# A change to a kernel

A Trainium2 kernel in Tile. Each change is traced through the code before it is run; then its result is given, and at the end why.

## The inputs

The reference program's inputs, by name, type and shape:

~~~text
r_token_idx: int32 [16384, 32]
r_mh1_idx: int32 [16384, 20]
r_mh2_idx: int32 [16384, 20]
r_mh3_idx: int32 [16384, 20]
r_oh1_idx: int32 [16384]
r_oh2_idx: int32 [16384]
r_oh3_idx: int32 [16384]
r_oh4_idx: int32 [16384]
L0_rec_word_emb: float32 [50000, 300]
L0_rec_emb_mh1: float32 [1000, 64]
L0_rec_emb_mh2: float32 [5000, 64]
L0_rec_emb_mh3: float32 [10000, 64]
L0_rec_emb_oh1: float32 [100, 64]
L0_rec_emb_oh2: float32 [50, 64]
L0_rec_emb_oh3: float32 [20, 64]
L0_rec_emb_oh4: float32 [1000, 64]
L0_rec_wide_mh1: float32 [1000, 1]
L0_rec_wide_mh2: float32 [5000, 1]
L0_rec_wide_mh3: float32 [10000, 1]
L0_rec_wide_oh1: float32 [100, 1]
L0_rec_wide_oh2: float32 [50, 1]
L0_rec_wide_oh3: float32 [20, 1]
L0_rec_wide_oh4: float32 [1000, 1]
L0_rec_W1: float32 [748, 1024]
L0_rec_b1: float32 [1024]
L0_rec_W2: float32 [1024, 512]
L0_rec_b2: float32 [512]
L0_rec_W3: float32 [512, 256]
L0_rec_b3: float32 [256]
L0_rec_Wd: float32 [256, 1]
L0_rec_bd: float32 [1]
~~~

## The kernel

This version passes the check below.

~~~python
from contextlib import ExitStack
import concourse.bass as bass
import concourse.tile as tile
from concourse import mybir
from concourse.masks import make_identity
from concourse._compat import with_exitstack
F32 = mybir.dt.float32
BF16 = mybir.dt.bfloat16
FP8 = mybir.dt.float8e3
I32 = mybir.dt.int32
U32 = mybir.dt.uint32
AF = mybir.ActivationFunctionType
ALU = mybir.AluOpType
AX = mybir.AxisListType
P = 128
N_TOK, TOK_D = 32, 300
N_MH, EMB = 20, 64
ROW = EMB + 1
D1, D2, D3 = 1024, 512, 256
TOK_GROUP = 2
TOK_LAG = 3
BLOCK = 512
HALF = P // 2
N_SMALL = 3 * N_MH + 4
ONEHOT = 6
STEPS = -(-HALF // ONEHOT)
LULL = 12
SMALL = ("o4", "e1", "e2", "e3", "o1", "o2", "o3")
WIDE_IN_FRONT = ("mh1", "mh3", "oh2")
G_COLS = TOK_D + 7 * ROW
IDX_MH = N_TOK
IDX_COLS = N_TOK + N_SMALL
@with_exitstack
def kernel_body(
    ctx: ExitStack,
    tc: tile.TileContext,
    idx: bass.AP,
    word: bass.AP,
    mh1: bass.AP,
    mh2: bass.AP,
    mh3: bass.AP,
    oh1: bass.AP,
    oh2: bass.AP,
    oh3: bass.AP,
    oh4: bass.AP,
    w1: bass.AP,
    b1: bass.AP,
    w2: bass.AP,
    b2: bass.AP,
    w3: bass.AP,
    b3: bass.AP,
    wd: bass.AP,
    bd: bass.AP,
    out: bass.AP,
):
    nc = tc.nc
    B = out.shape[0]
    NSUB = BLOCK // P
    M1, M2, M3 = D1 // P, D2 // P, D3 // P
    tables = {"o4": oh4, "e1": mh1, "e2": mh2, "e3": mh3, "o1": oh1, "o2": oh2, "o3": oh3}
    slices, n_h = {}, 0
    for f in SMALL:
        n = -(-tables[f].shape[0] // P)
        slices[f] = (n_h, n_h + n)
        n_h += n
    tokp = ctx.enter_context(tc.tile_pool(name="tok", bufs=2 * TOK_LAG))
    const = ctx.enter_context(tc.tile_pool(name="const", bufs=1))
    idxp = ctx.enter_context(tc.tile_pool(name="idx", bufs=2))
    keyp = ctx.enter_context(tc.tile_pool(name="keys", bufs=1))
    scp = ctx.enter_context(tc.tile_pool(name="sc", bufs=2))
    ohp = ctx.enter_context(tc.tile_pool(name="onehot", bufs=2))
    cp = ctx.enter_context(tc.tile_pool(name="counts", bufs=2))
    gp = ctx.enter_context(tc.tile_pool(name="g", bufs=NSUB + 1))
    wp = ctx.enter_context(tc.tile_pool(name="wide", bufs=2 * NSUB))
    xp = ctx.enter_context(tc.tile_pool(name="x", bufs=1))
    ps_h = ctx.enter_context(tc.tile_pool(name="ps_h", bufs=2, space=bass.MemoryType.PSUM))
    ps_c = ctx.enter_context(tc.tile_pool(name="ps_c", bufs=1, space=bass.MemoryType.PSUM))
    ps_g = ctx.enter_context(tc.tile_pool(name="ps_g", bufs=2, space=bass.MemoryType.PSUM))
    chunk_rows = [
        [(0, 128)],
        [(128, 256)],
        [(256, 300), (684, 748)],
        [(300, 428)],
        [(428, 556)],
        [(556, 684)],
    ]
    chunk_k = [sum(b - a for a, b in rows) for rows in chunk_rows]
    NK = len(chunk_rows)
    ident = const.tile([P, P], F32, name="ident")
    make_identity(nc, ident)
    ident_bf = const.tile([P, P], BF16, name="ident_bf")
    nc.vector.tensor_copy(ident_bf, ident)
    scale = const.tile([P, NK], F32, name="scale")
    nc.vector.memset(scale, 1.0)
    nc.vector.memset(scale[:, 0:2], 1.0 / N_TOK)
    nc.vector.memset(scale[0 : TOK_D - 256, 2:3], 1.0 / N_TOK)
    nc.vector.memset(scale[:, 3:4], 1.0 / N_MH)
    nc.vector.memset(scale[0:EMB, 4:5], 1.0 / N_MH)
    iota_i = const.tile([P, n_h], I32, name="iota_i")
    nc.gpsimd.iota(iota_i, pattern=[[1, n_h]], base=0, channel_multiplier=0)
    iota = const.tile([P, n_h], BF16, name="iota")
    nc.vector.tensor_copy(iota, iota_i)
    first = const.tile([P, 2, N_SMALL], I32, name="first")
    lookups = [("e1", N_MH), ("e2", N_MH), ("e3", N_MH), ("o1", 1), ("o2", 1), ("o3", 1), ("o4", 1)]
    at = 0
    for f, n in lookups:
        nc.vector.memset(first[:, :, at : at + n], slices[f][0])
        at += n
    terms = const.tile([P, n_h, 3 * ROW], BF16, name="terms")
    PART, CHUNK = n_h // 3, n_h // 6
    def load_tables(part0, tag):
        raw = xp.tile([P, PART, ROW], F32, name="raw", tag=tag)
        for f in SMALL:
            table, (h0, h1) = tables[f], slices[f]
            full, rest = divmod(table.shape[0], P)
            a, b = max(h0, part0), min(h0 + full, part0 + PART)
            if a < b:
                nc.sync.dma_start(
                    out=raw[:, a - part0 : b - part0, :],
                    in_=table[(a - h0) * P : (b - h0) * P, :].rearrange("(h p) d -> p h d", p=P),
                )
            if rest and part0 <= h0 + full < part0 + PART:
                nc.vector.memset(raw[:, h0 + full - part0, :], 0.0)
                nc.sync.dma_start(out=raw[0:rest, h0 + full - part0, :], in_=table[full * P :, :])
        return raw
    def convert_tables():
        tags = ("even", "odd")
        raws = [load_tables(k * PART, tags[k]) for k in range(2)]
        yield
        for part in range(n_h // PART):
            raw = raws[part]
            for a in range(0, PART, CHUNK):
                rows = raw[:, a : a + CHUNK, :]
                for c in range(3):
                    at = part * PART + a
                    term = terms[:, at : at + CHUNK, c * ROW : (c + 1) * ROW]
                    scale = 2.0 if c == 0 else 1.0
                    nc.scalar.activation(term, rows, AF.Copy, scale=scale)
                    if c < 2:
                        nc.vector.scalar_tensor_tensor(
                            rows, rows, scale, term, op0=ALU.mult, op1=ALU.subtract
                        )
                yield
            if part + 2 < n_h // PART:
                raws.append(load_tables((part + 2) * PART, tags[part % 2]))
    w1_sb = const.tile([P, NK, D1], F32, name="w1_sb")
    w2_sb = const.tile([P, M1, D2], F32, name="w2_sb")
    w3_sb = const.tile([P, M2, D3], F32, name="w3_sb")
    wd_sb = const.tile([P, M3], F32, name="wd_sb")
    b1_sb = const.tile([P, M1], F32, name="b1_sb")
    b2_sb = const.tile([P, M2], F32, name="b2_sb")
    b3_sb = const.tile([P, M3], F32, name="b3_sb")
    bd_sb = const.tile([1, 1], F32, name="bd_sb")
    def load_weights():
        for k, rows in enumerate(chunk_rows):
            at = 0
            for a, b in rows:
                nc.sync.dma_start(out=w1_sb[at : at + b - a, k, :], in_=w1[a:b, :])
                at += b - a
        nc.sync.dma_start(out=w2_sb, in_=w2.rearrange("(k p) m -> p k m", p=P))
        nc.sync.dma_start(out=w3_sb, in_=w3.rearrange("(k p) m -> p k m", p=P))
        for sb, dram in ((wd_sb, wd), (b1_sb, b1), (b2_sb, b2), (b3_sb, b3), (bd_sb, bd)):
            nc.sync.dma_start(out=sb, in_=dram)
    under_way = []
    def add_up(rows, g, first):
        a, b, n = rows[:, 0:TOK_D], rows[:, TOK_D : 2 * TOK_D], TOK_D
        if first:
            nc.vector.tensor_add(g[:, 0:n], a, b)
        else:
            nc.vector.tensor_add(a, a, b)
            nc.vector.tensor_add(g[:, 0:n], g[:, 0:n], a)
    def tokens(g, it):
        for q in range(N_TOK // TOK_GROUP):
            rows = tokp.tile([P, TOK_GROUP * TOK_D], F32, name="tok_rows")
            for t in range(TOK_GROUP):
                j = q * TOK_GROUP + t
                nc.gpsimd.indirect_dma_start(
                    out=rows[:, t * TOK_D : (t + 1) * TOK_D],
                    out_offset=None,
                    in_=word,
                    in_offset=bass.IndirectOffsetOnAxis(ap=it[:, j : j + 1], axis=0),
                )
            under_way.append((rows, g, q))
            if len(under_way) > TOK_LAG:
                rows, to, old_q = under_way.pop(0)
                add_up(rows, to, old_q == 0)
            yield 1
    def last_tokens():
        for rows, g, q in under_way:
            add_up(rows, g, q == 0)
    def load_indices(blk):
        b0 = blk * BLOCK
        it = idxp.tile([P, NSUB, N_TOK], I32, name="it")
        nc.sync.dma_start(
            out=it, in_=idx[b0 : b0 + BLOCK, 0:N_TOK].rearrange("(s p) c -> p s c", p=P)
        )
        ix = keyp.tile([P, NSUB // 2, 2, N_SMALL], I32, name="ix")
        for s in range(NSUB):
            nc.sync.dma_start(
                out=ix[(s % 2) * HALF : (s % 2 + 1) * HALF, s // 2],
                in_=idx[b0 + s * P : b0 + (s + 1) * P, IDX_MH:IDX_COLS].rearrange(
                    "(f p) c -> p f c", p=HALF
                ),
            )
        return it, ix
    def lookup_keys(ix):
        pairs = NSUB // 2
        low = keyp.tile([P, pairs, 2, N_SMALL], I32, name="low")
        nc.vector.tensor_single_scalar(low, ix, P - 1, op=ALU.bitwise_and)
        nc.vector.tensor_single_scalar(ix, ix, 7, op=ALU.logical_shift_right)
        keys = keyp.tile([P, pairs, 2, 2 * N_SMALL], BF16, name="keys")
        for r in range(pairs):
            view = keys[:, r].rearrange("p w (f c) -> p w f c", f=2)
            nc.vector.tensor_copy(view[:, 0], low[:, r])
            nc.vector.tensor_add(view[:, 1], ix[:, r], first)
        pk = ps_h.tile([P, pairs, 2, P], BF16, name="pk", tag="ph")
        for r in range(pairs):
            for w in range(2):
                nc.tensor.transpose(pk[:, r, w, :], keys[:, r, w, :], ident_bf)
        sc = scp.tile([P, pairs, 2, 2, HALF, 2], BF16, name="sc")
        n = pairs * 2 * P
        nc.vector.tensor_copy(
            sc.rearrange("p r w t b d -> p (r w t b) d"),
            pk.rearrange("p r w b -> p (r w b)").unsqueeze(2).to_broadcast([P, n, 2]),
        )
        return sc
    def one_hots(sc, s, i):
        b = i * ONEHOT
        rows = min(ONEHOT, HALF - b)
        row1 = ohp.tile([P, ONEHOT, P], BF16, name="row1")
        slice1 = ohp.tile([P, ONEHOT, n_h], BF16, name="slice1")
        for w, (one, n) in enumerate(((row1, P), (slice1, n_h))):
            shape = [P, rows, n // 2, 2]
            nc.vector.tensor_tensor(
                one[:, 0:rows, :].rearrange("p i (n d) -> p i n d", d=2),
                iota[:, 0:n].rearrange("p (n d) -> p n d", d=2).unsqueeze(1).to_broadcast(shape),
                sc[:, s // 2, w, s % 2, b : b + rows, :].unsqueeze(2).to_broadcast(shape),
                ALU.is_equal,
            )
        return row1, slice1
    def counts(cnt, hot, i):
        b = i * ONEHOT
        rows = min(ONEHOT, HALF - b)
        n = rows // 2
        pc = ps_c.tile([P, 2, 2, 512], F32, name="pc")
        for k in range(rows):
            for f in range(2):
                half = slice(f * HALF, (f + 1) * HALF)
                at = k % n * n_h
                nc.tensor.matmul(
                    pc[:, f, k // n, at : at + n_h],
                    hot[0][half, k, :],
                    hot[1][half, k, :],
                    start=True,
                    stop=True,
                )
        nc.scalar.activation(
            cnt[:, :, b : b + rows, :].rearrange("l f (g k) h -> l f g (k h)", g=2),
            pc[:, :, :, 0 : n * n_h],
            AF.Copy,
            scale=0.5,
            saturate=True,
        )
    def small_sums(g, cnt):
        by_slice = cnt.rearrange("l f p h -> l (f p) h")
        for i in (0, 2, 6, 4):
            pair = SMALL[i : i + 2]
            pg = ps_g.tile([P, 2, 3 * ROW], F32, name="pg")
            for j, f in enumerate(pair):
                h0, h1 = slices[f]
                for h in range(h0, h1):
                    nc.tensor.matmul(
                        pg[:, j, :], by_slice[:, :, h], terms[:, h, :], start=(h == h0), stop=(h == h1 - 1)
                    )
                    if h < h1 - 1:
                        yield 1
            at = TOK_D + i * ROW
            n = len(pair)
            nc.vector.tensor_reduce(
                g[:, at : at + n * ROW].rearrange("p (f d) -> p f d", f=n),
                pg[:, 0:n, :].rearrange("p f (c d) -> p f d c", c=3),
                AX.X,
                ALU.add,
            )
            yield n if i != 6 else n + LULL
    def wide_term(g):
        wide = wp.tile([P, 1], F32, name="wide")
        at = TOK_D + EMB
        nc.vector.tensor_reduce(
            wide,
            g[:, at : at + 6 * ROW].rearrange("p (c d) -> p c d", d=2 * ROW)[:, :, 0:2],
            AX.XY,
            ALU.add,
        )
        nc.vector.tensor_add(wide, wide, g[:, G_COLS - 1 : G_COLS])
        return wide
    def chunk(g, k):
        if k < 2:
            return g[:, k * P : (k + 1) * P]
        if k == 2:
            return g[:, 2 * P : TOK_D + EMB]
        at = TOK_D + (1 + 2 * (k - 3)) * ROW + 1
        return g[:, at : at + 2 * EMB]
    def transposed(gs):
        n = len(gs) * P
        x = xp.tile([P, NK, BLOCK], F32, name="x", tag="even")
        for k in range(NK):
            kk = chunk_k[k]
            pt = ps_h.tile([P, BLOCK], F32, name="pt", tag="ph")
            for s, g in enumerate(gs):
                nc.tensor.transpose(pt[:kk, s * P : (s + 1) * P], chunk(g, k), ident)
            nc.vector.tensor_scalar(
                x[:kk, k, 0:n], pt[:kk, 0:n], scale[:kk, k : k + 1], None, ALU.mult
            )
        return x
    def layer(dst, weights, bias, src, kks, n_out, n):
        for m in range(n_out):
            ph = ps_h.tile([P, BLOCK], F32, name="ph", tag="ph")
            for k, kk in enumerate(kks):
                nc.tensor.matmul(
                    ph[:, 0:n],
                    weights[:kk, k, m * P : (m + 1) * P],
                    src[:kk, k, 0:n],
                    start=(k == 0),
                    stop=(k == len(kks) - 1),
                )
                if k < len(kks) - 1:
                    yield 1
            nc.scalar.activation(dst[:, m, 0:n], ph[:, 0:n], AF.Relu, bias=bias[:, m : m + 1])
            yield 1
    def mlp(b0, x, wides):
        n = len(wides) * P
        h1 = xp.tile([P, M1, BLOCK], F32, name="h1", tag="odd")
        yield from layer(h1, w1_sb, b1_sb, x, chunk_k, M1, n)
        h2 = xp.tile([P, M2, BLOCK], F32, name="h2", tag="even")
        yield from layer(h2, w2_sb, b2_sb, h1, [P] * M1, M2, n)
        h3 = xp.tile([P, M3 + 1, BLOCK], F32, name="h3", tag="odd")
        yield from layer(h3, w3_sb, b3_sb, h2, [P] * M2, M3, n)
        po = ps_h.tile([1, BLOCK], F32, name="po", tag="ph")
        for k in range(M3):
            nc.tensor.matmul(
                po[:, 0:n], wd_sb[:, k : k + 1], h3[:, k, 0:n], start=(k == 0), stop=False
            )
        for s, wide in enumerate(wides):
            nc.tensor.matmul(
                po[:, s * P : (s + 1) * P], wide, ident, start=False, stop=(s == len(wides) - 1)
            )
        y = h3[0:1, M3, 0:n]
        nc.scalar.activation(y, po[:, 0:n], AF.Sigmoid, bias=bd_sb)
        nc.sync.dma_start(out=out[b0 : b0 + n, :].rearrange("n o -> o n"), in_=y)
        yield M3
    class Paced:
        def __init__(self, gen, size, n):
            self.gen, self.size, self.n = gen, size, n
            self.done = self.part = 0
        def go(self):
            self.part += 1
            while self.done * self.n < self.size * self.part:
                work = next(self.gen, None)
                if work is None:
                    return
                self.done += work
        def finish(self):
            for _ in self.gen:
                pass
    tiles = B // P
    mlp_size = NK * M1 + M1 * M2 + M2 * M3 + M3
    ctx.enter_context(tc.manual_schedule())
    sizes = [NSUB] * (tiles // NSUB - 1) + [NSUB - 2, 1, 1]
    it, ix = load_indices(0)
    tables_on_chip = convert_tables()
    next(tables_on_chip)
    sc = lookup_keys(ix)
    hot = one_hots(sc, 0, 0)
    gs, wides, layers, before, b0 = [], [], None, None, 0
    for t in range(tiles + 1):
        s = t % NSUB
        sums = None
        if before:
            sums = Paced(small_sums(*before), n_h + LULL, STEPS)
        if t < tiles:
            if s == 0 and t:
                it, sc = next_it, next_sc
            g = gp.tile([P, G_COLS], F32, name="g")
            cnt = cp.tile([P, 2, HALF, n_h], FP8, name="cnt", tag="counts")
            toks = Paced(tokens(g, it[:, s, :].bitcast(U32)), N_TOK // TOK_GROUP, STEPS)
        else:
            last_tokens()
        for i in range(STEPS):
            if t < tiles:
                hot_now = hot
                if s == 1 and i == 0 and t + NSUB < tiles:
                    next_it, ix = load_indices(t // NSUB + 1)
                if s == 2 and i == 0 and t + NSUB < tiles + 1:
                    next_sc = lookup_keys(ix)
                if i < STEPS - 1:
                    hot = one_hots(sc, s, i + 1)
                elif t + 1 < tiles:
                    hot = one_hots(next_sc if s == NSUB - 1 else sc, (s + 1) % NSUB, 0)
                counts(cnt, hot_now, i)
                if t == 0 and i % 3:
                    next(tables_on_chip, None)
                if t == 0 and i == STEPS - 1:
                    load_weights()
                toks.go()
            if sums:
                sums.go()
            if layers:
                layers.go()
        if before:
            sums.finish()
            gs.append(before[0])
            wides.append(wide_term(before[0]))
        before = (g, cnt) if t < tiles else None
        if t == 0:
            for _ in tables_on_chip:
                pass
        if len(gs) == sizes[0]:
            if layers:
                layers.finish()
            steps = STEPS * (sizes[1] if len(sizes) > 1 else 1)
            layers = Paced(mlp(b0, transposed(gs), wides), mlp_size, steps)
            b0 += len(gs) * P
            gs, wides, sizes = [], [], sizes[1:]
    layers.finish()
def kernel(**inputs):
    import numpy as np
    import concourse.bacc as bacc
    from concourse.bass_utils import run_bass_kernel_spmd
    a = {k: np.asarray(v) for k, v in inputs.items()}
    def w(name):
        return a["L0_rec_" + name]
    batch = a["r_token_idx"].shape[0]
    indices = [a["r_token_idx"], a["r_mh1_idx"], a["r_mh2_idx"], a["r_mh3_idx"]]
    indices += [a[f"r_oh{i}_idx"][:, None] for i in (1, 2, 3, 4)]
    laid = {"idx": np.concatenate(indices, axis=1), "word_emb": w("word_emb")}
    for t in ("mh1", "mh2", "mh3", "oh1", "oh2", "oh3", "oh4"):
        row = [w("emb_" + t), w("wide_" + t)]
        laid[t] = np.concatenate(row[::-1] if t in WIDE_IN_FRONT else row, axis=1)
    for i in (1, 2, 3):
        laid[f"W{i}"] = w(f"W{i}")
        laid[f"b{i}"] = w(f"b{i}").reshape(-1, P).T
    laid["Wd"] = w("Wd").reshape(-1, P).T
    laid["bd"] = w("bd").reshape(1, 1)
    nc = bacc.Bacc("TRN2", target_bir_lowering=False, num_devices=1)
    arrays, args = {}, []
    for name, x in laid.items():
        x = np.ascontiguousarray(x)
        arrays[f"in_{name}_dram"] = x
        args.append(
            nc.dram_tensor(
                f"in_{name}_dram", x.shape, mybir.dt.from_np(x.dtype), kind="ExternalInput"
            ).ap()
        )
    args.append(nc.dram_tensor("out_0_dram", (batch, 1), F32, kind="ExternalOutput").ap())
    with tile.TileContext(nc) as tc:
        kernel_body(tc, *args)
    r = run_bass_kernel_spmd(nc, [arrays], core_ids=[0])
    return r.results[0]["out_0_dram"]
~~~

## The check

Each version is built for the chip and then run in the instruction-level simulator with its race detector on. The run must end, and the outputs must be finite and agree with the reference within bounds. A version can fail by a data race, a semaphore race, a deadlock, NaN or inf, wrong values, a read of memory that it has not written, or a refusal by the build. The simulator fills memory that was never written with NaN and refuses most reads of bytes that still belong to an earlier tile. Tile gives a tile its slot at its first write; tiles of one tag take their slots in the order in which the code first writes them, while other ready work may be reordered; a deadlock over slots is found when the kernel is built. The race detector takes semaphore waits and drains, with what follows from them, as order. Queue order serves between TensorE's matmuls and transposes, except in the row-tile case below; on another engine it does not order a compute instruction's write after an earlier compute instruction's read, whatever the distance. It also counts as data races, when nothing orders them, two engines on one PSUM bank and 32-partition quadrant, reads included; two matmuls from different row tiles of one tiling mode into one bank and quadrant; and two Pool instructions in which different Q7 cores both read or both write the same 16 partitions, the cores being counted from each operand's start partition. A wait on an engine's compute instruction covers its earlier compute instructions. Most reads of SBUF or PSUM bytes last written under another tensor's name are refused, padding included.

## Change 1, to the kernel above

~~~diff
--- before.py
+++ after.py
@@ -25,6 +25,7 @@
 ONEHOT = 6
 STEPS = -(-HALF // ONEHOT)
 LULL = 12
+CHUNK_WORK = 2
 SMALL = ("o4", "e1", "e2", "e3", "o1", "o2", "o3")
 WIDE_IN_FRONT = ("mh1", "mh3", "oh2")
 G_COLS = TOK_D + 7 * ROW
@@ -213,6 +214,9 @@
             view = keys[:, r].rearrange("p w (f c) -> p w f c", f=2)
             nc.vector.tensor_copy(view[:, 0], low[:, r])
             nc.vector.tensor_add(view[:, 1], ix[:, r], first)
+        return keys
+    def key_columns(keys):
+        pairs = NSUB // 2
         pk = ps_h.tile([P, pairs, 2, P], BF16, name="pk", tag="ph")
         for r in range(pairs):
             for w in range(2):
@@ -301,9 +305,8 @@
             return g[:, 2 * P : TOK_D + EMB]
         at = TOK_D + (1 + 2 * (k - 3)) * ROW + 1
         return g[:, at : at + 2 * EMB]
-    def transposed(gs):
+    def transposed(x, gs):
         n = len(gs) * P
-        x = xp.tile([P, NK, BLOCK], F32, name="x", tag="even")
         for k in range(NK):
             kk = chunk_k[k]
             pt = ps_h.tile([P, BLOCK], F32, name="pt", tag="ph")
@@ -312,7 +315,7 @@
             nc.vector.tensor_scalar(
                 x[:kk, k, 0:n], pt[:kk, 0:n], scale[:kk, k : k + 1], None, ALU.mult
             )
-        return x
+            yield CHUNK_WORK
     def layer(dst, weights, bias, src, kks, n_out, n):
         for m in range(n_out):
             ph = ps_h.tile([P, BLOCK], F32, name="ph", tag="ph")
@@ -328,8 +331,10 @@
                     yield 1
             nc.scalar.activation(dst[:, m, 0:n], ph[:, 0:n], AF.Relu, bias=bias[:, m : m + 1])
             yield 1
-    def mlp(b0, x, wides):
+    def mlp(b0, gs, wides):
         n = len(wides) * P
+        x = xp.tile([P, NK, BLOCK], F32, name="x", tag="even")
+        yield from transposed(x, gs)
         h1 = xp.tile([P, M1, BLOCK], F32, name="h1", tag="odd")
         yield from layer(h1, w1_sb, b1_sb, x, chunk_k, M1, n)
         h2 = xp.tile([P, M2, BLOCK], F32, name="h2", tag="even")
@@ -364,13 +369,13 @@
             for _ in self.gen:
                 pass
     tiles = B // P
-    mlp_size = NK * M1 + M1 * M2 + M2 * M3 + M3
+    mlp_size = NK * (CHUNK_WORK + M1) + M1 * M2 + M2 * M3 + M3
     ctx.enter_context(tc.manual_schedule())
     sizes = [NSUB] * (tiles // NSUB - 1) + [NSUB - 2, 1, 1]
     it, ix = load_indices(0)
     tables_on_chip = convert_tables()
     next(tables_on_chip)
-    sc = lookup_keys(ix)
+    sc = key_columns(lookup_keys(ix))
     hot = one_hots(sc, 0, 0)
     gs, wides, layers, before, b0 = [], [], None, None, 0
     for t in range(tiles + 1):
@@ -392,7 +397,7 @@
                 if s == 1 and i == 0 and t + NSUB < tiles:
                     next_it, ix = load_indices(t // NSUB + 1)
                 if s == 2 and i == 0 and t + NSUB < tiles + 1:
-                    next_sc = lookup_keys(ix)
+                    next_keys = lookup_keys(ix)
                 if i < STEPS - 1:
                     hot = one_hots(sc, s, i + 1)
                 elif t + 1 < tiles:
@@ -403,6 +408,8 @@
                 if t == 0 and i == STEPS - 1:
                     load_weights()
                 toks.go()
+            if s == 2 and i == 1 and t + NSUB < tiles + 1:
+                next_sc = key_columns(next_keys)
             if sums:
                 sums.go()
             if layers:
@@ -419,7 +426,7 @@
             if layers:
                 layers.finish()
             steps = STEPS * (sizes[1] if len(sizes) > 1 else 1)
-            layers = Paced(mlp(b0, transposed(gs), wides), mlp_size, steps)
+            layers = Paced(mlp(b0, gs, wides), mlp_size, steps)
             b0 += len(gs) * P
             gs, wides, sizes = [], [], sizes[1:]
     layers.finish()
~~~

### Trace

**Step 1, the hunks in order.**
- Constant `CHUNK_WORK = 2`.
- `lookup_keys` now ends with `return keys`. `key_columns(keys)` holds the PE transposes into `pk` (tag "ph", `ps_h`, 2 slots) and the copy into `sc`.
- `transposed(x, gs)` becomes a generator that yields 2 after each of 6 chunks. It reads every `g` of the block (pool `gp`) and writes `pt` (tag "ph") and `x`.
- `mlp` takes `gs`, creates `x` (tag "even") itself and runs `transposed` lazily.
- `mlp_size` gains 6*2.
- The first `sc` uses both functions. `next_keys` is made at s == 2, i == 0, and `next_sc` at s == 2, i == 1.
- `Paced(mlp(b0, gs, wides), ...)` replaces the eager transposes. `gp` keeps `bufs=NSUB + 1`.

**Step 2, split of the keys.** Who writes `keys` before the transposes? `view[:, 0]` and `view[:, 1]` cover 2*64 = 128 columns of every (r, w), with N_SMALL = 64. `keyp` has one buffer, and the next `keys` is first written a block later, after `key_columns` at i == 1. The local `pairs = NSUB // 2` is redefined. `next_sc` is first read at s == 3, i == 10, in `one_hots(next_sc if s == NSUB - 1 else sc, ...)`. The conditions at i == 0 and i == 1 are identical, so the name exists. For t = tiles, s = 0 whenever tiles is a multiple of 4, so no call is made there. This part closes.

**Step 3, `pk` inside the MLP's PSUM rotation.** Can `pk` take the slot of an open `ph`? With 2 slots, an open `ph` holds one. `pk` takes the other, whose previous user has had its evacuation emitted. `pk` is evacuated at once by `tensor_copy`. The next `ph` is only created after the open one's activation, so no cycle arises. `pk` is 2*2*128*2 = 1024 bytes, one bank.

**Step 4, names and lists.** The lazy generator holds `gs`. The line `gs, wides, sizes = [], [], sizes[1:]` rebinds and does not clear, so the generator still sees the four tiles. `wides` has 8 slots, and its lifetime until the end of `mlp` is as before.

**Step 5, tags "even" and "odd".** `x` is first written in the first step after the creation of `mlp`. The preceding `layers.finish()` has emitted all of the previous MLP, including the reads of `h2` ("even") by layer 3. The table parts are finished at t == 0. Order of first writes is x, h1, h2, h3. Closed.

**Step 6, pacing size.** 6*(2+8) + 8*4 + 4*2 + 2 = 60+32+8+2 = 102. The yields are 12 + 48 + 32 + 8 + 2 = 102, which agrees. STEPS = ceil(64/6) = 11.

**Step 7, lifetimes of `g`.** `gp` has 5 slots. At the end of t = 4, `gs` = g0..g3, and g4 has been written during t = 4, so all five are occupied. Previously every transpose read of g0..g3 was emitted right there. Now none is. When is g5 first written, and when are the reads of g0 finished?

The first write of g5 is `nc.vector.tensor_add(g[:, 0:n], a, b)` in `add_up` with q == 0. At the start of t = 5, `under_way` holds three entries of tile 4. Appending q = 0, 1, 2 pops those, and appending q = 3 pops tile 5's q = 0. `toks` paces 16 over 11:
- step 0: 0 < 16, 11 < 16, so q0 and q1;
- step 1: 22 < 32, so q2;
- step 2: 33 < 48 and 44 < 48, so q3 and q4.

The first write of g5 therefore stands in step i = 2, before that step's `layers.go()`.

**Step 8, MLP pacing in t = 5.** With a following block of 4, steps = 44:
- step 0: 0 < 102, 88 < 102, so chunks 0 and 1;
- step 1: 176 < 204, so chunk 2;
- step 2: 264 < 306, so chunk 3, after `toks.go()`;
- step 3: 352 < 408, chunk 4;
- step 4: 440 < 510, chunk 5.

So chunks 3, 4 and 5 of g0 are read by instructions written after the add that needs its slot. If the next block is the 2-tile one (steps = 22), step 0 gives chunks 0 to 2 and step 1 gives 3 and 4 (132 < 204, 176 < 204). Chunk 5 still comes in step 2, after the add.

**Step 9, does this close into a cycle?** `ctx.enter_context(tc.manual_schedule())` stands before all this code, so the written order is taken as each engine's order; its body is not printed. The VectorE add to g5 waits for the release of g0, which depends on all accessors of g0, including the TensorE transpose of chunk 5. Before that transpose on TensorE stands `counts` of step 4, whose one-hots were written by VectorE in step 3, behind the add. Also, chunk 5's `pt` needs chunk 3's slot in `ps_h`, freed by the VectorE `tensor_scalar` of chunk 3, again behind the add. The Trainium skill states VectorE's queue is strict FIFO ("TensorE: Matmul & The Clock Gate"), so nothing behind the add can pass it. VectorE waits for TensorE and TensorE waits for VectorE.

**Step 10, could another slot serve?** g1, g2 and g3 are read by the same three late chunks. g4 is still being filled and is needed by `small_sums` in t = 5. None of the five is free. Could free reordering save it? If the scheduler could lift the chunk evacuations and one-hots above the waiting add, the transposes would finish. That would contradict a manual schedule, but its body is unseen, which leaves a residue of doubt.

**Step 11, remaining places.** A partial block (n = 256 or 128) writes and reads only `0:n` of `x`. The rows of chunk 2 (44+64 = 108) match `chunk_k`. The last `layers.finish()` drains everything. No new operand form appears, and SBUF size is unchanged.

**Step 12, weighing.** No value or race fault appears in the moved code. The standing fault is the sixth `g` demanding a slot in step 2 of t = 5, while three chunks of reads of all four older tiles come later in order. The forecast is a deadlock over slots, met when the kernel is built. Only a scheduler that reorders across the manual order would avoid it.

Verdict before the run: it deadlocks (chance of passing: 9 in 100).

### Result

The version deadlocked.

~~~text
DeadlockException: Deadlock detected!
Tile tok_rows_2771 (needed by I-2774, InstDMACopy from kernel.py::178) is waiting for a slot of tag 'tok_rows' (without tag= or offset=, a tile's tag is its name) of pool 'tok' (bufs=6); all of that tag's slots are held by tok_rows_2557, tok_rows_2566, tok_rows_2622, tok_rows_2670, tok_rows_2678, tok_rows_2724.
Tile g_2530 (needed by I-2677, InstTensorTensor from kernel.py::169) is waiting for a slot of tag 'g' (without tag= or offset=, a tile's tag is its name) of pool 'g' (bufs=5); all of that tag's slots are held by g_1051, g_1554, g_169, g_2042, g_556.
If the tiles on a line above must be live at the same time, raise bufs= for their tag or give some of them another tag.
  line 463, in kernel: with tile.TileContext(nc) as tc:
~~~

## Trying a fix

Steps 7 to 9 found this. `g_2530` is tile 5's `g`, I-2677 its first add. The five holders are tiles 0 to 4; `tok_rows_2771` waits behind that add. It is enough that all six chunks precede step 2, which smaller `CHUNK_WORK` supplies without extra SBUF.

~~~diff
--- before.py
+++ after.py
@@ -26,5 +26,5 @@
 STEPS = -(-HALF // ONEHOT)
 LULL = 12
-CHUNK_WORK = 2
+CHUNK_WORK = 0.75
 SMALL = ("o4", "e1", "e2", "e3", "o1", "o2", "o3")
 WIDE_IN_FRONT = ("mh1", "mh3", "oh2")
~~~

The size becomes 94.5. With 44 steps, step 0 emits chunks 0 to 2 (66 < 94.5, 99 not), and step 1 emits 3 to 5 (165 < 189). With 22 steps all six come in step 0. Every old read then precedes the next add. Space is unchanged and `Paced` takes fractions exactly here. The remaining risk is a fault hidden in the delayed `pk` or `x` writes. Chance of passing: 90 in 100.

The patched version passed the check.

The pass confirms that emitting all six chunks before the add in step 2 of t = 5 lets `gp` keep five slots; the patched version was not run on a chip. The patch cures the fault by moving the reads in the written order. It gives up part of the spreading: three chunks each in steps 0 and 1 with 44 steps, all six in step 0 with 22. The margin still hangs on the pacing numbers.

## Why change 1 failed

The rule is that a tile of a full tag gets its slot at its first write, only after the last accessor of an older holder. If, for every holder, that accessor stands later in the kept order and itself depends on the waiting write or on work queued behind it, no slot can come free. The slot rule comes from the check. That the order is kept under `tc.manual_schedule()` is inferred, since its body is not printed; the pass after a change of pacing alone agrees with it. Before the change, the eager `transposed(gs)` protected the early write.

On a chip. The build stops while the instructions are being ordered, so no program exists and nothing reaches a chip.

The trace in hindsight. The forecast of a deadlock was right. Steps 7 and 8 decided it, and they hold. Steps 9 and 10 rested on the unprinted body of `manual_schedule`; the deadlock shows that reordering did not save the version. The trace did not mention the second queue, on `tok_rows`, which is a consequence of the same waiting add. The patched version keeps the first write of g5 where step 7 puts it and changes only the pacing that step 8 counts.

To carry over. When eager reads of a pooled tile are turned into a paced generator, find the step in which the next tile of that tag is first written, and check that the last delayed read of at least one holder is emitted before it, or at least depends neither on that write nor on anything queued behind it.
